# A change to a kernel

A Trainium2 kernel in Tile for eight cores. Each change is traced through the code before it is run; then its result is given, and at the end why.

## The inputs

From the reference program:

~~~python
kernel_name = 'mk_prb_d1_jaxref_r4_cb0548'
~~~

The reference program's inputs, by name, type and shape, before any split over the cores:

~~~text
L0_attn_hidden_states: bfloat16 [2, 4096, 256]
L0_attn_W_in: bfloat16 [256, 1288]
L0_attn_conv_w: bfloat16 [768, 4]
L0_attn_conv_b: bfloat16 [768]
L0_attn_dt_bias: bfloat16 [8]
L0_attn_A_log: bfloat16 [8]
L0_attn_D: bfloat16 [8]
L0_attn_rms_w: bfloat16 [512]
L0_attn_W_out: bfloat16 [512, 256]
L0_attn_ln_g: bfloat16 [256]
L0_attn_ln_b: bfloat16 [256]
L0_ffn_weight: bfloat16 [256, 256]
L0_ffn_aux_weight1: bfloat16 [256, 256]
L0_ffn_aux_weight2: bfloat16 [256, 256]
L0_ffn_bias: bfloat16 [256]
~~~

## The kernel

This version passes the check below. Parts that the changes do not touch are left out, as marked.

~~~python
import numpy as np
import concourse.bass as bass
from concourse import mybir
from concourse.replica_groups import get_cc_xor_peer_info
F32 = mybir.dt.float32
BF16 = mybir.dt.bfloat16
ACT = mybir.ActivationFunctionType
ALU = mybir.AluOpType
ET = mybir.EngineType
PSUM = bass.MemoryType.PSUM
P = 128
NC = 8
T = P * NC
DM = 256
NH = 8
# ... lines 16 to 18 left out
def bc(ap, axis, n):
    return ap.unsqueeze(axis).to_broadcast(
        list(ap.shape[:axis]) + [n] + list(ap.shape[axis:])
    )
# ... lines 23 to 26 left out
def kernel(tc, ins, outs):
# ... lines 28 to 36 left out
    import contextlib
    with contextlib.ExitStack() as st:
        cp = st.enter_context(tc.sbuf_pool(name="cp", bufs=1))
        wk = st.enter_context(tc.sbuf_pool(name="wk", bufs=2))
        ps_big = st.enter_context(tc.psum_pool(name="ps_big", bufs=3))
        ps_st = st.enter_context(tc.psum_pool(name="ps_st", bufs=2))
        ps_sm = st.enter_context(tc.psum_pool(name="ps_sm", bufs=2))
        ps_ms = st.enter_context(tc.psum_pool(name="ps_ms", bufs=1))
        srecv = cp.tile([P, 3, 528], BF16, name="srecv")
        recv = cp.tile([P, 7, NC, DM], BF16, name="recv")
        nc.vector.memset(srecv[:], 0.0)
        cc = st.enter_context(
            tc.collective(
                replica_groups=[list(range(8))],
                shared_outs=[srecv[:], recv[:]],
                sems=1 + NC,
            )
        )
        pid = nc.sync.partition_id()
        x_sb = cp.tile([P, NC + 1, DM], BF16, name="x_sb")
        nc.vector.memset(x_sb[:, NC, :], 0.0)
        xv = hs[bass.ds(pid * T, T), :].rearrange("(c p) d -> p c d", p=P)
        nc.sync.dma_start(out=x_sb[:, 0:4, :], in_=xv[:, 0:4, :])
        nc.sync.dma_start(out=x_sb[:, 4:8, :], in_=xv[:, 4:8, :])
        hp_ = nc.sync.snap((pid * T + (2 * 4096 - 3)) % (2 * 4096))
        nc.sync.dma_start(out=x_sb[0:3, NC, :], in_=hs[bass.ds(hp_, 3), :])
        hmask = cp.tile([P, 1], F32, name="hmask")
        nc.sync.dma_start(out=hmask[0:3, :], in_=mask_tab[bass.ds(pid, 1), :].to_broadcast([3, 1]))
        alog = cp.tile([P, NH], BF16, name="alog")
        nc.scalar.dma_start(out=alog[:], in_=ins[pfx + "A_log"][:].unsqueeze(0).to_broadcast([P, NH]))
        dtb = cp.tile([P, NH], BF16, name="dtb")
        nc.scalar.dma_start(out=dtb[:], in_=ins[pfx + "dt_bias"][:].unsqueeze(0).to_broadcast([P, NH]))
        convw = cp.tile([P, 6, 2, 4], BF16, name="convw")
        cwv = ins[pfx + "conv_w"][:, :].rearrange("(t b c) k -> c t b k", b=2, c=64)
        for sh in range(2):
            nc.scalar.dma_start(out=convw[64 * sh:64 * sh + 64], in_=cwv)
        convb = cp.tile([P, 2], BF16, name="convb")
        nc.scalar.dma_start(out=convb[:], in_=ins[pfx + "conv_b"][512:768].rearrange("(t p) -> p t", p=P))
        w_sb = cp.tile([P, 2, 1288], BF16, name="w_sb")
        wv = w_in[:, :].rearrange("(k p) n -> p k n", p=P)
        nc.scalar.dma_start(out=w_sb[:, :, 512:1288], in_=wv[:, :, 512:1288])
        cbx = cp.tile([P, 512], BF16, name="cbx")
        nc.vector.memset(cbx[:], 0.0)
        nc.sync.dma_start(out=cbx[0:1, :], in_=ins[pfx + "conv_b"][0:512].unsqueeze(0))
        dsb = cp.tile([P, NH], BF16, name="dsb")
        nc.sync.dma_start(out=dsb[:], in_=ins[pfx + "D"][:].unsqueeze(0).to_broadcast([P, NH]))
        nc.sync.dma_start(out=w_sb[:, :, 0:512], in_=wv[:, :, 0:512])
        ffw = cp.tile([P, 3, 2, DM], BF16, name="ffw")
        for i, nm in enumerate(["L0_ffn_weight", "L0_ffn_aux_weight1", "L0_ffn_aux_weight2"]):
            nc.sync.dma_start(out=ffw[:, i], in_=ins[nm][:, :].rearrange("(k p) n -> p k n", p=P))
        wo_sb = cp.tile([P, 4, DM], BF16, name="wo_sb")
        nc.sync.dma_start(out=wo_sb[:], in_=ins[pfx + "W_out"][:, :].rearrange("(k p) n -> p k n", p=P))
        rmsw = cp.tile([P, 4], BF16, name="rmsw")
        nc.sync.dma_start(out=rmsw[:], in_=ins[pfx + "rms_w"][:].rearrange("(t p) -> p t", p=P))
        g_bc = cp.tile([P, DM], BF16, name="g_bc")
        nc.sync.dma_start(out=g_bc[:], in_=ins[pfx + "ln_g"][:].unsqueeze(0).to_broadcast([P, DM]))
        b_bc = cp.tile([P, DM], BF16, name="b_bc")
        nc.sync.dma_start(out=b_bc[:], in_=ins[pfx + "ln_b"][:].unsqueeze(0).to_broadcast([P, DM]))
        fbias = cp.tile([P, DM], BF16, name="fbias")
        nc.vector.memset(fbias[:], 0.0)
        nc.sync.dma_start(out=fbias[0:1, :], in_=ins["L0_ffn_bias"][:].unsqueeze(0))
        ones = cp.tile([P, P], BF16, name="ones")
        nc.vector.memset(ones[:], 1.0)
        ident = cp.tile([P, P], BF16, name="ident")
        nc.gpsimd.affine_select(out=ident[:], in_=ones[:], pattern=[[-1, P]], compare_op=ALU.is_equal,
                                fill=0.0, base=0, channel_multiplier=1)
        triu = cp.tile([P, P], BF16, name="triu")
        nc.gpsimd.affine_select(out=triu[:], in_=ones[:], pattern=[[1, P]], compare_op=ALU.is_ge,
                                fill=0.0, base=0, channel_multiplier=-1)
        slow = cp.tile([P, P], BF16, name="slow")
        nc.gpsimd.affine_select(out=slow[:], in_=ones[:], pattern=[[-1, P]], compare_op=ALU.is_gt,
                                fill=0.0, base=0, channel_multiplier=1)
        e0 = cp.tile([P, P], BF16, name="e0")
        nc.gpsimd.affine_select(out=e0[:], in_=ones[:], pattern=[[0, P]], compare_op=ALU.is_equal,
                                fill=0.0, base=0, channel_multiplier=1)
        inv512 = cp.tile([P, 1], BF16, name="inv512")
        nc.vector.memset(inv512[:], 1.0 / 512.0)
        epsc = cp.tile([P, 1], F32, name="epsc")
        nc.vector.memset(epsc[:], EPS)
        cdiag = cp.tile([P, 6, 2, 2, 64], BF16, name="cdiag")
        order = [4, 0, 1, 2, 3]
        for ts in (slice(4, 6), slice(0, 2), slice(2, 4)):
            for sh in range(2):
                pr = slice(64 * sh, 64 * sh + 64)
                nc.gpsimd.affine_select(
                    out=cdiag[pr, ts].rearrange("p t b k c -> p (t b k) c"),
                    in_=convw[pr, ts].rearrange("p t b (k two) -> p (t b k) two", two=2)[:, :, sh:sh + 1].to_broadcast([64, 8, 64]),
                    pattern=[[0, 8], [-1, 64]], compare_op=ALU.is_equal, fill=0.0, base=0, channel_multiplier=1)
        dident = cp.tile([P, NH, P], BF16, name="dident")
        warm = ps_ms.tile([P, 512], F32, name="warm", tag="ms")
        wrhs = cp.tile([P, 512], BF16, name="wrhs")
        nc.vector.memset(wrhs[:], 0.0)
# ... lines 129 to 136 stand in the diff
        nbias = cp.tile([P, NC + 1], F32, name="nbias")
        xn = cp.tile([P, NC + 1, DM], BF16, name="xn")
        xnT = cp.tile([P, 2, T], BF16, name="xnT")
        xnTh = cp.tile([P, 2, 4], BF16, name="xnTh")
        def ln_norm(eng, c):
            eng.tensor_scalar(out=xn[:, c, :], in0=x_sb[:, c, :], scalar1=mv[:, c, 0:1],
                              scalar2=rstd[:, c:c + 1], op0=ALU.subtract, op1=ALU.mult)
        def ln_stats(cs):
            for c in cs:
                nc.vector.bn_stats(out=st6[:, c, :], in_=x_sb[:, c, :])
            for c in cs:
                nc.vector.bn_aggr(out=mv[:, c, :], in_=st6[:, c, :])
        def ln_rstd(lo, hi):
            nc.scalar.activation(rstd[:, lo:hi], mv[:, lo:hi, 1], ACT.Ln, bias=epsc[:])
            nc.scalar.activation(rstd[:, lo:hi], rstd[:, lo:hi], ACT.Exp, scale=-0.5)
        def ln_apply(lo):
            hi = lo + 4
            nc.vector.scalar_tensor_tensor(out=nbias[:, lo:hi], in0=mv[:, lo:hi, 0], scalar=-1.0, in1=rstd[:, lo:hi],
                                           op0=ALU.mult, op1=ALU.mult)
            ln_norm(nc.vector, lo)
            ln_norm(nc.vector, lo + 1)
            ln_norm(nc.vector, lo + 3)
            nc.scalar.activation(xn[:, lo + 2, :], x_sb[:, lo + 2, :], ACT.Identity, bias=nbias[:, lo + 2:lo + 3],
                                 scale=rstd[:, lo + 2:lo + 3])
        def xn_transpose(hf):
            for k in range(2):
                pt = ps_sm.tile([P, 512], BF16, name="pt", tag="sm")
                for j in range(4):
                    nc.tensor.transpose(pt[:, j * P:(j + 1) * P], xn[:, hf * 4 + j, k * P:(k + 1) * P], ident[:])
                nc.scalar.copy(xnT[:, k, hf * 512:(hf + 1) * 512], pt[:])
        ln_stats([0, 1, 2, 3])
        ln_rstd(0, 4)
        ln_stats([4, 5])
        ln_apply(0)
        xn_transpose(0)
        ln_stats([6, 7, NC])
        ln_rstd(4, 9)
        nc.vector.tensor_mul(rstd[0:3, NC:NC + 1], rstd[0:3, NC:NC + 1], hmask[0:3, :])
        ln_apply(4)
        ln_norm(nc.vector, NC)
        aexp = cp.tile([P, NH], F32, name="aexp")
        nc.scalar.activation(aexp[:], alog[:], ACT.Exp)
        xn_transpose(1)
        pth = ps_sm.tile([P, 2, 4], BF16, name="pth", tag="sm")
        for k in range(2):
            nc.tensor.transpose(pth[:, k, :], xn[:, NC, k * P:(k + 1) * P], ident[:, 0:4])
        nc.vector.tensor_copy(xnTh[:], pth[:])
        pre = cp.tile([P, 6, T + 4], BF16, name="pre")
        act = cp.tile([P, 2, T], BF16, name="act")
        convbf = cp.tile([P, 2], F32, name="convbf")
        nc.vector.tensor_copy(convbf[:], convb[:])
        def pre_proj(hf, t):
            pp = ps_big.tile([P, 512], F32, name="pp", tag="big")
            for k in range(2):
# ... lines 191 to 197 stand in the diff
                for sh in range(2):
                    nc.sync.dma_start(out=stk[64 * sh:64 * sh + 64, ts, b, j0:j1],
                                      in_=pre[64 * b:64 * b + 64, ts, j0 + sh:j1 + sh])
        def conv(hf, t):
            pc = ps_big.tile([P, 512], F32, name="pc", tag="big")
            for p in range(2):
                for b in range(2):
                    nc.tensor.matmul(pc[64 * b:64 * b + 64, :], lhsT=cdiag[:, t, b, p, :],
                                     rhs=stk[:, t, b, 1 + 2 * p + hf * 512:1 + 2 * p + hf * 512 + 512],
                                     start=(p == 0), stop=(p == 1), skip_group_check=True)
            nc.scalar.activation(act[:, t - 4, hf * 512:(hf + 1) * 512], pc[:], ACT.Silu, bias=convbf[:, t - 4:t - 3])
        php = ps_sm.tile([P, 6, 4], F32, name="php", tag="sm")
        for t in range(6):
            for k in range(2):
# ... lines 212 to 279 stand in the diff
        btok = cp.tile([P, NC, P], BF16, name="btok")
        sl = cp.tile([P, NC - 1, 512], BF16, name="sl")
        def b_tok(hf):
            pb = ps_sm.tile([P, 512], BF16, name="pb", tag="sm")
            for j in range(4):
# ... lines 285 to 291 stand in the diff
                    for p in range(2):
                        nc.tensor.matmul(px[:, t * P + 64 * b:t * P + 64 * b + 64],
                                         lhsT=stk[:, t, b, 1 + 2 * p + c * P:1 + 2 * p + (c + 1) * P],
# ... lines 295 to 305 stand in the diff
                nc.scalar.copy(sl[:, 0, :], pst[:])
                return
            sn = sl[:, c, :] if c < NC - 1 else ssend[:, 0:512]
            sd = wk.tile([P, 512], BF16, name="sd")
            nc.vector.tensor_tensor(out=heads(sd[:]), in0=heads(sl[:, c - 1, :]), in1=per_head(dec[:, c, :]), op=ALU.mult)
# ... lines 311 to 317 stand in the diff
            nc.scalar.activation(zs[:, t, hf * 512:(hf + 1) * 512], pz[:], ACT.Silu)
        fT = cp.tile([P, 2, DM], BF16, name="fT")
        uT = cp.tile([P, 2, DM], BF16, name="uT")
        fw = cp.tile([P, 2, DM], BF16, name="fw")
        def ffn_w(step):
            if step == 0:
                ptw = ps_sm.tile([P, 2, DM], BF16, name="ptw", tag="sm")
# ... lines 325 to 345 stand in the diff
            for j in range(2):
                nc.tensor.matmul(pf[:, j, :], lhsT=e0[:], rhs=fbias[:], start=True, stop=False)
                for k in range(2):
                    nc.tensor.matmul(pf[:, j, :], lhsT=xnT[:, k, (c + j) * P:(c + j + 1) * P], rhs=fw[:, k, :],
                                     start=False, stop=(k == 1))
            th = wk.tile([P, 2, DM], BF16, name="th")
            nc.scalar.activation(th[:], pf[:], ACT.Tanh)
            nc.gpsimd.tensor_tensor(out=tsum[:, c:c + 2], in0=tsum[:, c:c + 2], in1=th[:], op=ALU.add)
        gm = cp.tile([P, NC, P], BF16, name="gm")
        cdec = ecsb
        def g_half(hf):
            pg = ps_sm.tile([P, 4, P], F32, name="pg", tag="sm")
            for j in range(4):
                c = hf * 4 + j
                nc.tensor.matmul(pg[:, j, :], lhsT=act[:, 0, c * P:(c + 1) * P], rhs=act[:, 1, c * P:(c + 1) * P],
                                 start=True, stop=True)
            nc.vector.tensor_tensor(out=gm[:, hf * 4:hf * 4 + 4, :], in0=pg[:], in1=bc(triu[:], 1, 4), op=ALU.mult)
# ... lines 363 to 410 stand in the diff
            for q2 in range(q + 1, 4):
                peer = get_cc_xor_peer_info(arm.logical, q ^ q2, node_id_4=arm.node_id_4)
                cc.remote_dma(srecv[:, q, :], ssend[:], remote_sem=cc.sems[0], pid=peer.peer_pid,
                              routing_id=peer.peer_routing_id, dma_engine_mask=peer.peer_dma_mask)
            inc = 0
            for q2 in range(q):
                peer_l = arm.logical ^ q ^ q2
                inc += bin(get_cc_xor_peer_info(peer_l, q ^ q2, node_id_4=arm.node_id_4).peer_dma_mask).count("1")
            if inc:
                cc.wait_inc(cc.sems[0], inc, acquire=[srecv[:]])
        dAtri = cp.tile([P, NC, NH, P], BF16, name="dAtri")
        def tri(c):
            nc.gpsimd.affine_select(out=dAtri[:, c], in_=bc(dA[:, c, :], 2, P), pattern=[[0, NH], [1, P]],
                                    compare_op=ALU.is_ge, fill=0.0, base=0, channel_multiplier=-1)
        tri(0)
# ... lines 426 to 446 stand in the diff
        sI = pre[:].rearrange("p t j -> p (t j)")[:, 0:NC * 512].rearrange("p (c j) -> p c j", c=NC)
        msum = ps_ms.tile([P, 512], F32, name="msum", tag="ms")
# ... lines 449 to 463 stand in the diff
            s0 = sI[:, 0, :]
            ta = wk.tile([P, 512], BF16, name="ta")
            nc.vector.tensor_tensor(out=heads(ta[:]), in0=heads(srecv[:, 0, 0:512]), in1=per_head(drx[:, 1]), op=ALU.mult)
            nc.vector.tensor_tensor(out=ta[:], in0=ta[:], in1=srecv[:, 1, 0:512], op=ALU.add)
            nc.vector.tensor_tensor(out=heads(ta[:]), in0=heads(ta[:]), in1=per_head(drx[:, 2]), op=ALU.mult)
            nc.vector.tensor_tensor(out=s0, in0=ta[:], in1=srecv[:, 2, 0:512], op=ALU.add)
# ... lines 470 to 478 stand in the diff
                nc.tensor.matmul(o(h), lhsT=heads(xtok[:, c, :])[:, h // 2, :, h % 2], rhs=dident[:, h, :],
                                 start=(h < 2), stop=False, skip_group_check=True)
            for h in range(NH):
                nc.tensor.matmul(o(h), lhsT=heads(xdt[:, c, :])[:, h // 2, :, h % 2], rhs=mm[:, h, :], start=False,
                                 stop=False, skip_group_check=True)
            if c:
                for h in range(NH):
                    nc.tensor.matmul(o(h), lhsT=heads(sl[:, c - 1, :])[:, h // 2, :, h % 2], rhs=cdec[:, c, h, :],
                                     start=False, stop=False, skip_group_check=True)
# ... lines 488 to 497 stand in the diff
            for t in range(4):
# ... lines 499 to 542 stand in the diff
            base = arm.logical - rank
            if rank:
                peer = get_cc_xor_peer_info(arm.logical, rank, node_id_4=arm.node_id_4)
                for c in range(NC):
                    cc.remote_dma(recv[:, rank - 1, c, :], obuf[:, c, :], remote_sem=cc.sems[1 + c], pid=peer.peer_pid,
                                  routing_id=peer.peer_routing_id, dma_engine_mask=peer.peer_dma_mask)
            else:
                inc = sum(
                    bin(get_cc_xor_peer_info(base + r, r, node_id_4=arm.node_id_4).peer_dma_mask).count("1")
                    for r in range(1, 8)
                )
                for c in range(NC):
                    nc.sync.dma_start(out=ov[:, 0, c, :], in_=obuf[:, c, :])
                    cc.wait_inc(cc.sems[1 + c], inc, acquire=[recv[:, :, c, :]])
                    nc.sync.dma_start(out=ov[:, 1:8, c, :], in_=recv[:, :, c, :])
~~~

## The check

Each version is built for the chip and then run in the instruction-level simulator with its race detector on. The run must end, and the outputs must be finite and agree with the reference within bounds. A version can fail by a data race, a semaphore race, a deadlock, NaN or inf, wrong values, a read of memory that it has not written, or a refusal by the build. The simulator fills memory that was never written with NaN and refuses most reads of bytes that still belong to an earlier tile. Tile gives a tile its slot at its first write; tiles of one tag take their slots in the order in which the code first writes them, while other ready work may be reordered; a deadlock over slots is found when the kernel is built.

## Change 1, to the kernel above

~~~diff
--- before.py
+++ after.py
@@ -129,8 +129,7 @@
         for i in range(16):
             nc.tensor.matmul(warm[:], lhsT=ones[:], rhs=wrhs[:], start=True, stop=True)
         nc.scalar.preload_act_table_set("natural_log_exp_and_others")
-        ms1 = st.enter_context(contextlib.ExitStack())
-        ms1.enter_context(tc.manual_schedule(engines={ET.Activation, ET.DVE}))
+        st.enter_context(tc.manual_schedule(engines={ET.Activation, ET.DVE, ET.PE}))
         st6 = cp.tile([P, NC + 1, 6], F32, name="st6")
         mv = cp.tile([P, NC + 1, 2], F32, name="mv")
         rstd = cp.tile([P, NC + 1], F32, name="rstd")
@@ -191,7 +190,10 @@
                 nc.tensor.matmul(pp[:], lhsT=w_sb[:, k, 512 + t * P:512 + (t + 1) * P],
                                  rhs=xnT[:, k, hf * 512:(hf + 1) * 512], start=(k == 0), stop=(k == 1))
             dst = pre[:, t, 4 + hf * 512:4 + (hf + 1) * 512]
-            nc.scalar.copy(dst, pp[:])
+            if hf == 0 and t != 5:
+                nc.scalar.copy(dst, pp[:])
+            else:
+                nc.vector.tensor_copy(dst, pp[:])
         stk = cp.tile([P, 6, 2, T + 4], BF16, name="stk")
         def stack(ts, j0, j1):
             for b in range(2):
@@ -212,68 +214,6 @@
                 nc.tensor.matmul(php[:, t, :], lhsT=w_sb[:, k, 512 + t * P:512 + (t + 1) * P], rhs=xnTh[:, k, :],
                                  start=(k == 0), stop=(k == 1))
         nc.vector.tensor_copy(pre[:, :, 1:4], php[:, :, 0:3])
-        dtp = ps_sm.tile([P, NC, NH], F32, name="dtp", tag="sm")
-        for c in range(NC):
-            for k in range(2):
-                nc.tensor.matmul(dtp[:, c, :], lhsT=xnT[:, k, c * P:(c + 1) * P], rhs=w_sb[:, k, 1280:1288],
-                                 start=(k == 0), stop=(k == 1))
-        pre_proj(0, order[0])
-        pre_proj(0, order[1])
-        dtr = cp.tile([P, NC, NH], F32, name="dtr")
-        nc.vector.tensor_tensor(out=dtr[:], in0=dtp[:], in1=bc(dtb[:], 1, NC), op=ALU.add)
-        dta = cp.tile([P, NC * NH], F32, name="dta")
-        dtf = dtr[:].rearrange("p c h -> p (c h)")
-        nc.vector.scalar_tensor_tensor(out=dta[:], in0=dtf, scalar=-1.0, in1=dtf, op0=ALU.mult, op1=ALU.min)
-        nc.scalar.activation(dta[:], dta[:], ACT.Exp)
-        nc.scalar.activation(dta[:], dta[:], ACT.Ln, bias=1.0)
-        pre_proj(0, order[2])
-        pre_proj(0, order[3])
-        wst = cp.tile([P, 4, 6], F32, name="wst")
-        wmv = cp.tile([P, 4, 2], F32, name="wmv")
-        for t in range(2):
-            nc.vector.bn_stats(out=wst[:, t, :], in_=wo_sb[:, t, :])
-        dt = cp.tile([P, NC, NH], BF16, name="dt")
-        nc.vector.scalar_tensor_tensor(out=dta[:], in0=dtf, scalar=0.0, in1=dta[:], op0=ALU.max, op1=ALU.add)
-        dA = cp.tile([P, NC, NH], BF16, name="dA")
-        nc.vector.scalar_tensor_tensor(out=dA[:], in0=dta[:].rearrange("p (c h) -> p c h", h=NH), scalar=-1.0,
-                                       in1=bc(aexp[:], 1, NC), op0=ALU.mult, op1=ALU.mult)
-        nc.vector.tensor_copy(dt[:].rearrange("p c h -> p (c h)"), dta[:])
-        dAf = dA[:].rearrange("p c h -> p (c h)")
-        cums = ps_sm.tile([P, 5, 64], F32, name="cums", tag="sm")
-        nc.tensor.matmul(cums[:, 0, :], lhsT=slow[:], rhs=dAf, start=True, stop=True)
-        nc.tensor.matmul(cums[:, 1, :], lhsT=ones[:], rhs=dAf, start=True, stop=True)
-        for c in range(NC):
-            nc.tensor.matmul(cums[:, 2, c * NH:64], lhsT=ones[:], rhs=bc(dA[:, c, :], 1, NC - c), start=(c == 0),
-                             stop=(c == NC - 1), skip_group_check=True)
-        for t in range(2, 4):
-            nc.vector.bn_stats(out=wst[:, t, :], in_=wo_sb[:, t, :])
-        for t in range(4):
-            nc.vector.bn_aggr(out=wmv[:, t, :], in_=wst[:, t, :])
-        nc.tensor.matmul(cums[0:64, 3:5, :], lhsT=dAf, rhs=triu[:], start=True, stop=True)
-        decs = cp.tile([P, 3, NC, NH], BF16, name="decs")
-        nc.scalar.activation(decs[:].rearrange("p a c h -> p (a c h)"), cums[:, 0:3, :].rearrange("p a n -> p (a n)"),
-                             ACT.Exp)
-        dec, cumd = decs[:, 1], decs[:, 2]
-        ecs = cp.tile([64, P], BF16, name="ecs")
-        nc.scalar.activation(ecs[:], cums[0:64, 3:5, :].rearrange("p a n -> p (a n)"), ACT.Exp)
-        fdec = cp.tile([P, NC, NH], BF16, name="fdec")
-        nc.vector.tensor_tensor(out=fdec[:].rearrange("p c h -> p (c h)"), in0=decs[:, 0].rearrange("p c h -> p (c h)"),
-                                in1=dta[:], op=ALU.mult)
-        ssend = cp.tile([P, 528], BF16, name="ssend")
-        nc.vector.tensor_copy(ssend[:, 512:528].bitcast(F32), cums[:, 2, 56:64])
-        rmsf = cp.tile([P, 4], F32, name="rmsf")
-        nc.vector.tensor_copy(rmsf[:], rmsw[:])
-        woc = cp.tile([P, 4, DM], BF16, name="woc")
-        for t in range(4):
-            nc.vector.tensor_scalar(out=woc[:, t, :], in0=wo_sb[:, t, :], scalar1=wmv[:, t, 0:1],
-                                    scalar2=rmsf[:, t:t + 1], op0=ALU.subtract, op1=ALU.mult)
-        pre_proj(0, order[4])
-        stack(slice(4, 5), 1, 515)
-        stack(slice(0, 4), 1, 515)
-        ms1.close()
-        st.enter_context(tc.manual_schedule(engines={ET.Activation}))
-        nc.gpsimd.affine_select(out=dident[:], in_=bc(dsb[:], 2, P), pattern=[[0, NH], [-1, P]],
-                                compare_op=ALU.is_equal, fill=0.0, base=0, channel_multiplier=1)
         ecsb = cp.tile([P, NC, NH, P], BF16, name="ecsb")
         xtok = cp.tile([P, NC, 512], BF16, name="xtok")
         xdt = cp.tile([P, NC, 512], BF16, name="xdt")
@@ -285,7 +225,7 @@
                 nc.tensor.transpose(pb[:, j * P:(j + 1) * P], act[:, 0, (hf * 4 + j) * P:(hf * 4 + j + 1) * P], ident[:])
             nc.scalar.copy(btok[:, hf * 4:hf * 4 + 4, :].rearrange("p c n -> p (c n)"), pb[:])
         def conv_x(c):
-            px = ps_st.tile([P, 512], F32, name="px", tag="st")
+            px = ps_big.tile([P, 512], F32, name="px", tag="big")
             nc.tensor.matmul(px[:], lhsT=e0[:], rhs=cbx[:], start=True, stop=False, skip_group_check=True)
             for t in range(4):
                 for b in range(2):
@@ -295,11 +235,14 @@
                                          rhs=cdiag[:, t, b, p, :], start=False, stop=(p == 1), skip_group_check=True)
             nc.scalar.activation(xtok[:, c, :].rearrange("p (t q two) -> p t two q", t=4, two=2),
                                  px[:].rearrange("p (t two q) -> p t two q", t=4, two=2), ACT.Silu)
-        def state_chunk(c):
-            xf = wk.tile([P, 512], BF16, name="xf")
+        xfs = {}
+        def x_scale(c):
+            xf = xfs[c] = wk.tile([P, 512], BF16, name="xf", bufs=3)
             nc.vector.tensor_tensor(out=heads(xf[:]), in0=heads(xtok[:, c, :]), in1=per_head(fdec[:, c, :]), op=ALU.mult)
             nc.gpsimd.tensor_tensor(out=heads(xdt[:, c, :]), in0=heads(xtok[:, c, :]), in1=per_head(dt[:, c, :]),
                                     op=ALU.mult)
+        def state_chunk(c):
+            xf = xfs.pop(c)
             pst = ps_st.tile([P, 512], F32, name="pst", tag="st")
             nc.tensor.matmul(pst[:], lhsT=btok[:, c, :], rhs=xf[:], start=True, stop=True)
             if c == 0:
@@ -311,7 +254,7 @@
             nc.vector.tensor_tensor(out=sn, in0=sd[:], in1=pst[:], op=ALU.add)
         zs = cp.tile([P, 4, T], BF16, name="zs")
         def z_proj(hf, t):
-            pz = ps_big.tile([P, 512], F32, name="pz", tag="big")
+            pz = ps_sm.tile([P, 512], F32, name="pz", tag="sm")
             for k in range(2):
                 nc.tensor.matmul(pz[:], lhsT=w_sb[:, k, t * P:(t + 1) * P], rhs=xnT[:, k, hf * 512:(hf + 1) * 512],
                                  start=(k == 0), stop=(k == 1))
@@ -325,21 +268,21 @@
                 for i in range(2):
                     for j in range(2):
                         nc.tensor.transpose(ptw[:, j, i * P:(i + 1) * P], ffw[:, 0, i, j * P:(j + 1) * P], ident[:])
-                nc.scalar.copy(fT[:], ptw[:])
+                nc.vector.tensor_copy(fT[:], ptw[:])
             elif step == 1:
                 pu = ps_sm.tile([P, 2, DM], F32, name="pu", tag="sm")
                 for e in range(2):
                     for k in range(2):
                         nc.tensor.matmul(pu[:, e, :], lhsT=ffw[:, 1, k, e * P:(e + 1) * P], rhs=fT[:, k, :],
                                          start=(k == 0), stop=(k == 1))
-                nc.scalar.copy(uT[:], pu[:])
+                nc.vector.tensor_copy(uT[:], pu[:])
             else:
                 pu2 = ps_sm.tile([P, 2, DM], F32, name="pu2", tag="sm")
                 for i in range(2):
                     for k in range(2):
                         nc.tensor.matmul(pu2[:, i, :], lhsT=uT[:, k, i * P:(i + 1) * P], rhs=ffw[:, 2, k, :],
                                          start=(k == 0), stop=(k == 1))
-                nc.scalar.copy(fw[:], pu2[:])
+                nc.vector.tensor_copy(fw[:], pu2[:])
         tsum = cp.tile([P, NC, DM], BF16, name="tsum")
         def ffn(c):
             pf = ps_sm.tile([P, 2, DM], F32, name="pf", tag="sm")
@@ -363,48 +306,112 @@
         def c_decay(c):
             nc.vector.tensor_tensor(out=cdec[:, c], in0=ecsb[:, c], in1=bc(act[:, 1, c * P:(c + 1) * P], 1, NH),
                                     op=ALU.mult)
-        for t in order:
-            pre_proj(1, t)
+        dtp = ps_sm.tile([P, NC, NH], F32, name="dtp", tag="sm")
+        for c in range(NC):
+            for k in range(2):
+                nc.tensor.matmul(dtp[:, c, :], lhsT=xnT[:, k, c * P:(c + 1) * P], rhs=w_sb[:, k, 1280:1288],
+                                 start=(k == 0), stop=(k == 1))
+        pre_proj(0, order[0])
+        pre_proj(0, order[1])
+        dtr = cp.tile([P, NC, NH], F32, name="dtr")
+        nc.vector.tensor_tensor(out=dtr[:], in0=dtp[:], in1=bc(dtb[:], 1, NC), op=ALU.add)
+        dta = cp.tile([P, NC * NH], F32, name="dta")
+        dtf = dtr[:].rearrange("p c h -> p (c h)")
+        nc.vector.scalar_tensor_tensor(out=dta[:], in0=dtf, scalar=-1.0, in1=dtf, op0=ALU.mult, op1=ALU.min)
+        nc.scalar.activation(dta[:], dta[:], ACT.Exp)
+        nc.scalar.activation(dta[:], dta[:], ACT.Ln, bias=1.0)
+        pre_proj(0, order[2])
+        pre_proj(0, order[3])
+        wst = cp.tile([P, 4, 6], F32, name="wst")
+        wmv = cp.tile([P, 4, 2], F32, name="wmv")
+        ffn_w(0)
+        dt = cp.tile([P, NC, NH], BF16, name="dt")
+        nc.vector.scalar_tensor_tensor(out=dta[:], in0=dtf, scalar=0.0, in1=dta[:], op0=ALU.max, op1=ALU.add)
+        dA = cp.tile([P, NC, NH], BF16, name="dA")
+        nc.vector.scalar_tensor_tensor(out=dA[:], in0=dta[:].rearrange("p (c h) -> p c h", h=NH), scalar=-1.0,
+                                       in1=bc(aexp[:], 1, NC), op0=ALU.mult, op1=ALU.mult)
+        nc.vector.tensor_copy(dt[:].rearrange("p c h -> p (c h)"), dta[:])
+        dAf = dA[:].rearrange("p c h -> p (c h)")
+        cums = ps_sm.tile([P, 5, 64], F32, name="cums", tag="sm")
+        nc.tensor.matmul(cums[:, 0, :], lhsT=slow[:], rhs=dAf, start=True, stop=True)
+        nc.tensor.matmul(cums[:, 1, :], lhsT=ones[:], rhs=dAf, start=True, stop=True)
+        for c in range(NC):
+            nc.tensor.matmul(cums[:, 2, c * NH:64], lhsT=ones[:], rhs=bc(dA[:, c, :], 1, NC - c), start=(c == 0),
+                             stop=(c == NC - 1), skip_group_check=True)
+        nc.tensor.matmul(cums[0:64, 3:5, :], lhsT=dAf, rhs=triu[:], start=True, stop=True)
+        decs = cp.tile([P, 3, NC, NH], BF16, name="decs")
+        nc.scalar.activation(decs[:].rearrange("p a c h -> p (a c h)"), cums[:, 0:3, :].rearrange("p a n -> p (a n)"),
+                             ACT.Exp)
+        dec, cumd = decs[:, 1], decs[:, 2]
+        ecs = cp.tile([64, P], BF16, name="ecs")
+        nc.scalar.activation(ecs[:], cums[0:64, 3:5, :].rearrange("p a n -> p (a n)"), ACT.Exp)
+        fdec = cp.tile([P, NC, NH], BF16, name="fdec")
+        nc.vector.tensor_tensor(out=fdec[:].rearrange("p c h -> p (c h)"), in0=decs[:, 0].rearrange("p c h -> p (c h)"),
+                                in1=dta[:], op=ALU.mult)
+        ssend = cp.tile([P, 528], BF16, name="ssend")
+        nc.vector.tensor_copy(ssend[:, 512:528].bitcast(F32), cums[:, 2, 56:64])
+        ffn_w(1)
+        pre_proj(0, order[4])
+        stack(slice(4, 5), 1, 515)
+        stack(slice(0, 4), 1, 515)
+        nc.scalar.preload_act_table_set("silu_and_others")
+        nc.gpsimd.affine_select(out=dident[:], in_=bc(dsb[:], 2, P), pattern=[[0, NH], [-1, P]],
+                                compare_op=ALU.is_equal, fill=0.0, base=0, channel_multiplier=1)
+        pre_proj(1, 4)
         stack(slice(4, 5), 515, 1027)
+        pre_proj(1, 0)
+        z_proj(0, 0)
+        pre_proj(1, 1)
+        conv(0, 4)
+        pre_proj(1, 2)
+        ffn_w(2)
+        z_proj(0, 1)
+        pre_proj(1, 3)
         stack(slice(0, 4), 515, 1027)
+        b_tok(0)
+        pre_proj(0, 5)
+        z_proj(0, 2)
+        pre_proj(1, 5)
+        stack(slice(5, 6), 1, 1027)
         nc.sync.dma_start(out=ecs_dram[:, :], in_=ecs[:])
         nc.sync.dma_start(out=ecsb[:].rearrange("p c h l -> p (c h l)"),
                           in_=ecs_dram[:, :].rearrange("a b -> (a b)").unsqueeze(0).to_broadcast([P, 64 * P]))
-        ffn_w(0)
-        nc.scalar.preload_act_table_set("silu_and_others")
-        z_proj(0, 0)
-        z_proj(0, 1)
-        ffn_w(1)
-        conv(0, 4)
-        b_tok(0)
-        z_proj(0, 2)
+        z_proj(0, 3)
+        ffn(0)
         conv_x(0)
-        ffn_w(2)
         conv_x(1)
+        x_scale(0)
+        z_proj(1, 0)
+        conv_x(2)
+        x_scale(1)
         state_chunk(0)
-        z_proj(0, 3)
-        conv_x(2)
+        conv(1, 4)
+        conv_x(3)
+        x_scale(2)
         state_chunk(1)
-        pre_proj(0, 5)
-        conv_x(3)
-        state_chunk(2)
-        pre_proj(1, 5)
-        stack(slice(5, 6), 1, 1027)
-        conv(1, 4)
-        state_chunk(3)
         b_tok(1)
         conv_x(4)
-        z_proj(1, 0)
+        x_scale(3)
+        state_chunk(2)
+        z_proj(1, 1)
         conv_x(5)
+        x_scale(4)
+        state_chunk(3)
+        z_proj(1, 2)
+        conv_x(6)
+        x_scale(5)
         state_chunk(4)
-        z_proj(1, 1)
-        conv_x(6)
+        z_proj(1, 3)
+        conv_x(7)
+        x_scale(6)
         state_chunk(5)
-        z_proj(1, 2)
-        conv_x(7)
+        conv(0, 5)
+        x_scale(7)
         state_chunk(6)
-        z_proj(1, 3)
+        conv(1, 5)
+        g_half(0)
         state_chunk(7)
+        g_half(1)
         for arm in tc.SwitchCoreId([ET.Pool], n=128):
             rank = arm.logical % 8
             q = rank % 4
@@ -426,21 +433,26 @@
         tri(1)
         for c in range(NC):
             nc.gpsimd.tensor_tensor(out=tsum[:, c], in0=x_sb[:, c, :], in1=b_bc[:], op=ALU.add)
-        conv(0, 5)
-        conv(1, 5)
-        ffn(0)
-        g_half(0)
+        c_decay(0)
         ffn(2)
-        g_half(1)
+        c_decay(1)
         ffn(4)
+        c_decay(2)
         ffn(6)
+        c_decay(3)
         for c in range(2, NC):
             tri(c)
-        for c in range(NC):
-            c_decay(c)
+        rmsf = cp.tile([P, 4], F32, name="rmsf")
+        nc.vector.tensor_copy(rmsf[:], rmsw[:])
+        woc = cp.tile([P, 4, DM], BF16, name="woc")
+        for t in range(4):
+            nc.vector.bn_stats(out=wst[:, t, :], in_=wo_sb[:, t, :])
+        for t in range(4):
+            nc.vector.bn_aggr(out=wmv[:, t, :], in_=wst[:, t, :])
+        for t in range(4):
+            nc.vector.tensor_scalar(out=woc[:, t, :], in0=wo_sb[:, t, :], scalar1=wmv[:, t, 0:1],
+                                    scalar2=rmsf[:, t:t + 1], op0=ALU.subtract, op1=ALU.mult)
         nc.scalar.preload_act_table_set("natural_log_exp_and_others")
-        mms = {}
-        ys = {}
         pos = {}
         hcs = {}
         obuf = cp.tile([P, NC, DM], BF16, name="obuf")
@@ -449,15 +461,15 @@
         r1 = cp.tile([P, NC], F32, name="r1")
         r2 = cp.tile([P, NC], F32, name="r2")
         ss2 = cp.tile([P, NC], F32, name="ss2")
-        def decay_matrix(c):
-            mm = dAtri[:, c]
+        ees = {}
+        def seg_exp(c):
+            ees[c] = wk.tile([P, NH, P], BF16, name="ee")
             for i in range(2):
                 seg = ps_big.tile([P, 4, P], F32, name="seg", tag="big")
                 nc.tensor.matmul(seg[:], lhsT=slow[:], rhs=dAtri[:, c, 4 * i:4 * i + 4, :], start=True, stop=True)
-                ee = wk.tile([P, 4, P], BF16, name="ee")
-                nc.scalar.activation(ee[:], seg[:], ACT.Exp)
-                nc.vector.tensor_tensor(out=mm[:, 4 * i:4 * i + 4, :], in0=ee[:], in1=bc(gm[:, c, :], 1, 4), op=ALU.mult)
-            mms[c] = mm
+                nc.scalar.activation(ees[c][:, 4 * i:4 * i + 4, :], seg[:], ACT.Exp)
+        def decay_mul(c):
+            nc.vector.tensor_tensor(out=dAtri[:, c], in0=ees.pop(c)[:], in1=bc(gm[:, c, :], 1, NH), op=ALU.mult)
         def init_state():
             drx = cp.tile([P, 3, NH], BF16, name="drx")
             nc.scalar.activation(drx[:, 1:3], srecv[:, 1:3, 512:528].bitcast(F32), ACT.Exp)
@@ -470,9 +482,10 @@
             for c in range(1, NC):
                 eng = nc.vector if c < 3 else nc.gpsimd
                 eng.tensor_tensor(out=heads(sI[:, c, :]), in0=heads(s0), in1=per_head(cumd[:, c - 1]), op=ALU.mult)
-        def y_chunk(c):
-            py = ps_st.tile([P, 4, P], F32, name="py", tag="st")
-            mm = mms.pop(c)
+        pys, yqs = {}, {}
+        def y_mm(c):
+            py = pys[c] = ps_st.tile([P, 4, P], F32, name="py", tag="st")
+            mm = dAtri[:, c]
             def o(h):
                 return py[64 * (h % 2):64 * (h % 2) + 64, h // 2, :]
             for h in range(NH):
@@ -488,10 +501,14 @@
             for h in range(NH):
                 nc.tensor.matmul(o(h), lhsT=heads(sI[:, c, :])[:, h // 2, :, h % 2], rhs=cdec[:, c, h, :],
                                  start=False, stop=True, skip_group_check=True)
+        def y_gate(c):
             y = wk.tile([P, 4, P], BF16, name="y")
-            nc.vector.tensor_tensor(out=y[:], in0=py[:], in1=zs[:, :, c * P:(c + 1) * P], op=ALU.mult)
+            nc.vector.tensor_tensor(out=y[:], in0=pys.pop(c)[:], in1=zs[:, :, c * P:(c + 1) * P], op=ALU.mult)
             ysq = wk.tile([P, 4, P], BF16, name="ysq")
             nc.scalar.activation(ysq[:], y[:], ACT.Square)
+            yqs[c] = y, ysq
+        def out_proj(c):
+            y, ysq = yqs.pop(c)
             if c % 2 == 0:
                 pos[c // 2] = ps_sm.tile([P, 2, DM], F32, name="po", tag="sm")
             po = pos[c // 2][:, c % 2, :]
@@ -499,44 +516,54 @@
                 nc.tensor.matmul(po, lhsT=y[:, t, :], rhs=woc[:, t, :], start=(t == 0), stop=(t == 3))
             for t in range(4):
                 nc.tensor.matmul(msum[:, c:c + 1], lhsT=ysq[:, t, :], rhs=inv512[:], start=(t == 0), stop=(t == 3))
-        def norm_a(p):
-            rr = r1[:, 2 * p:2 * p + 2]
-            nc.scalar.activation(rr, msum[:, 2 * p:2 * p + 2], ACT.Ln, bias=epsc[:])
-            nc.scalar.activation(rr, rr, ACT.Exp, scale=-0.5)
-            for j in range(2):
-                c = 2 * p + j
+        def norm_a(lo, hi):
+            nc.scalar.activation(r1[:, lo:hi], msum[:, lo:hi], ACT.Ln, bias=epsc[:])
+            nc.scalar.activation(r1[:, lo:hi], r1[:, lo:hi], ACT.Exp, scale=-0.5)
+            for c in range(lo, hi):
                 hcs[c] = wk.tile([P, DM], BF16, name="hc", bufs=4)
-                nc.vector.scalar_tensor_tensor(out=hcs[c][:], in0=pos[p][:, j, :], scalar=r1[:, c:c + 1],
+                nc.vector.scalar_tensor_tensor(out=hcs[c][:], in0=pos[c // 2][:, c % 2, :], scalar=r1[:, c:c + 1],
                                                in1=xn[:, c, :], op0=ALU.mult, op1=ALU.add)
-        def norm_b(p):
-            for j in range(2):
-                c = 2 * p + j
+        def norm_b(lo, hi):
+            for c in range(lo, hi):
                 hsq = wk.tile([P, DM], BF16, name="hsq")
                 nc.scalar.activation(hsq[:], hcs[c][:], ACT.Square, scale=1.0 / 16.0, accum_out=ss2[:, c:c + 1])
-        def norm_c(p):
-            rr = r2[:, 2 * p:2 * p + 2]
-            nc.scalar.activation(rr, ss2[:, 2 * p:2 * p + 2], ACT.Ln, bias=epsc[:])
-            nc.scalar.activation(rr, rr, ACT.Exp, scale=-0.5)
-            for j in range(2):
-                c = 2 * p + j
+            nc.scalar.activation(r2[:, lo:hi], ss2[:, lo:hi], ACT.Ln, bias=epsc[:])
+            nc.scalar.activation(r2[:, lo:hi], r2[:, lo:hi], ACT.Exp, scale=-0.5)
+        def norm_c(lo, hi):
+            for c in range(lo, hi):
                 uu = wk.tile([P, DM], BF16, name="uu")
                 nc.vector.scalar_tensor_tensor(out=uu[:], in0=hcs[c][:], scalar=r2[:, c:c + 1], in1=g_bc[:],
                                                op0=ALU.mult, op1=ALU.mult)
                 nc.vector.tensor_tensor(out=obuf[:, c, :], in0=uu[:], in1=tsum[:, c, :], op=ALU.add)
-        decay_matrix(0)
-        decay_matrix(1)
+        seg_exp(0)
         init_state()
-        for i in range(NC + 3):
-            if i + 2 < NC:
-                decay_matrix(i + 2)
-            if i % 2 == 0 and 2 <= i <= NC:
-                norm_a(i // 2 - 1)
-            if i < NC:
-                y_chunk(i)
-            if i % 2 == 0 and 2 <= i <= NC:
-                norm_b(i // 2 - 1)
-            if i % 2 == 1 and 3 <= i:
-                norm_c((i - 3) // 2)
+        decay_mul(0)
+        seg_exp(1)
+        c_decay(4)
+        decay_mul(1)
+        seg_exp(2)
+        c_decay(5)
+        y_mm(0)
+        decay_mul(2)
+        for i in range(NC):
+            if i + 1 < NC:
+                y_mm(i + 1)
+            y_gate(i)
+            if i + 3 < NC:
+                seg_exp(i + 3)
+            out_proj(i)
+            if i % 2 == 1 and i >= 3:
+                norm_c(i - 3, i - 1)
+            if i + 3 < NC:
+                decay_mul(i + 3)
+            if i < 2:
+                c_decay(6 + i)
+            if i % 2 == 1:
+                norm_a(i - 1, i + 1)
+            if i % 2 == 0 and i >= 2:
+                norm_b(i - 2, i)
+        norm_b(NC - 2, NC)
+        norm_c(NC - 2, NC)
         ov = out[:, :, :].rearrange("b t d -> (b t) d").rearrange("(r c p) d -> p r c d", r=8, p=P)
         for arm in tc.SwitchCoreId([ET.Pool, ET.SP], n=128):
             rank = arm.logical % 8
~~~

### Trace

Step 1. The hunks, in order.
- Line 129: one `manual_schedule` over `Activation`, `DVE` and `PE` replaces the closable `ms1`.
- `pre_proj`: the evacuation goes to DVE for `hf == 1` or `t == 5`.
- After `php`: the dt/cums/decs/ssend block, the wst/woc work and the dident select leave this place.
- `conv_x`: `px` goes from tag `st` to tag `big`. `state_chunk` splits into `x_scale` (`xf`, bufs=3) and the matmul.
- `z_proj`: `pz` goes from tag `big` to tag `sm`. `ffn_w`: three copies go to DVE.
- Line 363: the dt block returns with `ffn_w(0)` and `ffn_w(1)` inside it, followed by a new order of pre_proj, z_proj, conv, b_tok, conv_x, x_scale and state_chunk, and with `ffn(0)` after `z_proj(0, 3)`.
- - Line 426: `conv(0, 5)`, `conv(1, 5)`, `ffn(0)` and the g_half calls are gone here; the `c_decay` loop gives way to single calls for chunks 0 to 3, and the wst/rmsf/woc work comes in.
- Tail: `decay_matrix` splits into `seg_exp`/`decay_mul` (`ee` is now [128, 8, 128]); `y_chunk` splits into `y_mm`, `y_gate` and `out_proj`; the norms take ranges.

Step 2. With PE in code order, can a `sm` slot (bufs 2) be waited on by something that must come first? First writes run php, dtp, ptw, cums, pu, pz, pz, pu2, and so on. dtp is last read by the `dtr` add, before `ffn_w(0)`. cums is last read by the copy into `ssend[:, 512:528]`, before `ffn_w(1)`. When pu asks for a slot, ptw has already been read by the `fT` copy. Each pz, pb, pg and pf is read inside its own function. In the tail, po for pair 0 is written at i=0 and 1 and read by `norm_a(0, 2)` at i=1; pair 1 begins at i=2, and pair 3 is read at i=7. Every release precedes the later request in code order.

Step 3. Tags `big` and `st`. pp, pc, px and seg are each evacuated directly after their matmuls, so three slots never hold a tile awaiting later code. For `st`: `y_mm(0)` takes one slot; at i=0 `y_mm(1)` takes the other, then `y_gate(0)` frees the first. At i=3 `y_mm(4)` needs the slot of py 2, read by `y_gate(2)` one trip earlier. At i=7 no `y_mm` is issued. The pools still total 3+2+2+1 = 8 banks.

Step 4. SBUF tags. xf: `x_scale(0)`, `x_scale(1)`, `state_chunk(0)`, `x_scale(2)`; at most two are live against three slots. ee: index 0 is consumed by `decay_mul(0)` before `seg_exp(1)`, and index 3 is written and consumed inside i=0. hc, four slots: `norm_c(0, 2)` at i=3 precedes `norm_a(2, 4)`, and `norm_c(4, 6)` at i=7 precedes `norm_a(6, 8)`; the closing `norm_b(6, 8)` and `norm_c(6, 8)` finish the range. No starvation there.

Step 5. Are the moved convolution reads covered? `conv(0, 4)` reads stk columns 1 to 514 of t=4, filled by `stack(slice(4, 5), 1, 515)`, which takes pre up to column 515 from `pre_proj(0, 4)` and the halo from php. `conv_x(4)` reads columns 513 to 642, filled in part by `stack(slice(0, 4), 515, 1027)` after `pre_proj(1, 3)`. `conv(0, 5)` follows `stack(slice(5, 6), 1, 1027)`, itself after both `pre_proj(0, 5)` and `pre_proj(1, 5)`. Both g_half calls and every `c_decay` come after `conv(1, 5)`. Covered.

Step 6. The other early uses: `ffn_w(0)` needs only ffw and ident; `fdec`, `dt` and `dec` are assigned before `x_scale(0)` and `state_chunk(1)`. `ecsb` is filled by the broadcast DMA before `c_decay(0)`. `c_decay(6)` and `c_decay(7)` at i=0 and 1 precede `y_mm(6)` at i=5. `woc` is written before `out_proj(0)`. These all have writers.

Step 7. `ffn(0)` now sits after `z_proj(0, 3)`. Its reads are fw from `ffn_w(2)`, xnT, fbias, e0 and one more: `nc.gpsimd.tensor_tensor(out=tsum[:, c:c + 2], in0=tsum[:, c:c + 2], in1=th[:], op=ALU.add)`. Who has written `tsum[:, 0:2]` by then? The tile is created by `tsum = cp.tile([P, NC, DM], BF16, name="tsum")`, with no memset beside it. The only writer other than ffn is the loop after `tri(1)`: `nc.gpsimd.tensor_tensor(out=tsum[:, c], in0=x_sb[:, c, :], in1=b_bc[:], op=ALU.add)`. That loop remains context in the diff and still stands behind the first `SwitchCoreId` block, far below the new call.

Step 8. Could the scheduler put the initialisation first, Pool not being under manual order? The dependencies come from code order. The read-modify-write in `ffn(0)` is traced first, and the loop's write of `tsum[:, 0]` and `tsum[:, 1]` is then a write after that access, so it must wait for it. Reordering cannot help. With c=0 the add covers chunks 0 and 1, 512 bf16 elements per partition that no instruction has filled. Tile makes the later write wait, so this is not a race but a fixed order the wrong way round.

Step 9. What follows the bad read, if it is let through? in0 is unwritten memory, NaN in the simulator, and the sum is then NaN in chunks 0 and 1. The later loop overwrites both with `x_sb + b_bc`, so the NaN does not stay, but the tanh of chunks 0 and 1 is lost; `ffn(2)`, `ffn(4)` and `ffn(6)` are after the loop and touch chunks 2 to 7 correctly. If the read itself were let through, `norm_c(0, 2)` would put a sum without the ffn term into `obuf[:, 0]` and `obuf[:, 1]`. Finite but wrong values would thus be the second symptom.

Step 10. The remaining places, briefly. The DVE copies read PSUM and write SBUF, which the Trainium skill's PSUM page allows for VectorE. The in-place `decay_mul` writes `dAtri[:, c]` after both seg matmuls have read it, in code order. The act set `silu_and_others` is loaded before the first Silu, and no Exp occurs until `natural_log_exp_and_others` is preloaded.

Step 11. Slots, stacks and the tail hold up in the printed lines. The one fault is certain on every schedule: the Pool add in `ffn(0)` reads `tsum[:, 0:2]` before its initialising loop. It should be met as a read of never-written memory; NaN on the way and wrong values in chunks 0 and 1 are the forms it would take if the read itself went unnoticed.

Verdict before the run: it reads memory that it has not written, or goes out of bounds (chance of passing: 4 in 100).

### Result

The version was refused by the build.

~~~text
ValueError: Not enough space for pool "wk" with 21 kb per partition, max_allocated=0 in MemoryType.SB. There was 20.09375 kb per partition left
Pool allocated at kernel.py:57
~~~

## Trying a fix

The message says that pool `wk` needs 21 kb per partition where 20.09375 kb are left. Recounted in bytes, slots included: `xf` 3072, `ee` 4096, `sd`, `th`, `ta`, `y`, `ysq` and `hc` 2048 each, `hsq` and `uu` 1024 each, together 21504, or 21 kb. Before the change the sum was 18432: `bufs=3` on `xf` added 1024, and the `ee` of [P, NH, P] added 2048. A repair has to free at least 928 bytes. `ta` is allocated once, in `init_state`, so its second slot of 1024 bytes is never used; `bufs=1` there keeps both enlarged buffers. The refusal hid the fault of steps 7 and 8: `ffn(0)` reads `tsum[:, 0:2]` before its loop fills it. That loop must precede the call.

~~~diff
--- before.py
+++ after.py
@@ -378,4 +378,6 @@
                           in_=ecs_dram[:, :].rearrange("a b -> (a b)").unsqueeze(0).to_broadcast([P, 64 * P]))
         z_proj(0, 3)
+        for c in range(NC):
+            nc.gpsimd.tensor_tensor(out=tsum[:, c], in0=x_sb[:, c, :], in1=b_bc[:], op=ALU.add)
         ffn(0)
         conv_x(0)
@@ -432,6 +434,4 @@
         tri(0)
         tri(1)
-        for c in range(NC):
-            nc.gpsimd.tensor_tensor(out=tsum[:, c], in0=x_sb[:, c, :], in1=b_bc[:], op=ALU.add)
         c_decay(0)
         ffn(2)
@@ -475,5 +475,5 @@
             nc.scalar.activation(drx[:, 1:3], srecv[:, 1:3, 512:528].bitcast(F32), ACT.Exp)
             s0 = sI[:, 0, :]
-            ta = wk.tile([P, 512], BF16, name="ta")
+            ta = wk.tile([P, 512], BF16, name="ta", bufs=1)
             nc.vector.tensor_tensor(out=heads(ta[:]), in0=heads(srecv[:, 0, 0:512]), in1=per_head(drx[:, 1]), op=ALU.mult)
             nc.vector.tensor_tensor(out=ta[:], in0=ta[:], in1=srecv[:, 1, 0:512], op=ALU.add)
~~~

`wk` falls to 20480 bytes, or 20 kb, and fits with 96 bytes to spare. One slot suffices because only one `ta` tile ever exists. The moved loop reads only `x_sb` and `b_bc`, both loaded above, and now precedes every `ffn` call, so the sums keep their tanh term. The narrow margin would fail if another SBUF user came later. A slot deadlock under the PE order remains possible, but the recount of the tags finds none. Chance of passing: 85 in 100.

The patched version passed the check.

The run confirms that 20 kb fits and that both edits together pass; neither was tested alone, and the patched version was not run on a chip. The `ta` hunk cures the refusal for the check, the moved loop cures the early read of `tsum`. Both larger buffers and the early `ffn(0)` stay. What goes is a slot no second tile used, and the loop's place behind the sends. `hsq`, never read, could also take one slot.

## Why change 1 failed

A pool's need is the sum over its tags of bytes per partition times slots, and it must fit in what the other pools leave. The message reports both sides of that comparison.

The second rule, which this run did not reach, is that a read-modify-write needs an earlier writer in code order. The initialising loop stood before every `ffn` call until the change moved `ffn(0)` above it.

On a chip. The build refuses this version, so no program exists and nothing reaches a chip.

The trace in hindsight. What step 4 says of the slots is true, but it stopped short. It checked `xf` and `ee` for slot starvation only and closed with "No starvation there"; that the enlarged pool still fitted SBUF was assumed. Step 1 had already noted `xf` with bufs=3 and `ee` as [128, 8, 128].

Adding the printed `cp` tiles, each padded to 32 bytes, gives about 192256 bytes. Against the roughly 208 KiB that the Trainium skill's SBUF page calls usable on trn2, about 20736 bytes remain. That is within 160 bytes of the message's figure and below what `wk` asks, so the refusal could be computed beforehand.

Steps 7 and 8 found a second fault that the code supports. It was never run by itself, because the build stopped first, and the patched version passed with it mended. Step 11 was wrong to call it "the one fault" and to expect it as the failure. Step 2 also misstates one order: `ffn_w(2)` stands before `z_proj(0, 1)`, so the first writes run pz, pu2, pz and not pz, pz, pu2. Its conclusion about the slots is not affected.

To carry over. When a change adds `bufs` or a tag, or widens a tile, in an SBUF pool of a nearly full kernel, sum every tag's bytes times its slots and compare that with what the other pools leave, before tracing any order of reads and writes.
